# A change to a kernel

A Trainium2 kernel in raw Bass. Each change is traced through the code before it is run; then its result is given, and at the end why.

## The inputs

From the reference program:

~~~python
kernel_name = 'mk_perceiver_d1_seqx_r2_b2b66c'
~~~

The reference program's inputs, by name, type and shape:

~~~text
x: float32 [1, 256, 512]
ctx_1024: float32 [1, 25088, 512]
L0_xattn_Wq: float32 [512, 512]
L0_xattn_Wk: float32 [512, 512]
L0_xattn_Wv: float32 [512, 512]
L0_xattn_Wo: float32 [512, 512]
L0_attn_Wqk: float32 [512, 1024]
L0_attn_bqk: float32 [1024]
L0_attn_Wv: float32 [512, 512]
L0_attn_bv: float32 [512]
L0_attn_Wn: float32 [512, 16]
L0_attn_bn: float32 [16]
L0_attn_Wo: float32 [512, 512]
L0_attn_bo: float32 [512]
L0_ffn_w1_w: float32 [2048, 512]
L0_ffn_w1_s: float32 [2048]
L0_ffn_w2_w: float32 [2048, 512]
L0_ffn_w2_s: float32 [2048]
L0_ffn_h1_w: float32 [2048, 2048]
L0_ffn_h1_s: float32 [2048]
L0_ffn_h2_w: float32 [2048, 2048]
L0_ffn_h2_s: float32 [2048]
L0_ffn_w3_w: float32 [512, 2048]
L0_ffn_w3_s: float32 [512]
~~~

## The kernel

This version passes the check below. Parts that the changes do not touch are left out, as marked.

~~~python
from contextlib import ExitStack
import numpy as np
import concourse.bass as bass
from concourse import mybir
F32 = mybir.dt.float32
F32R = mybir.dt.float32r
I32 = mybir.dt.int32
BF16 = mybir.dt.bfloat16
ALU = mybir.AluOpType
ACT = mybir.ActivationFunctionType
P = 128
L = 256
E = 512
S = 25088
H = 16
D = E // H
# ... lines 17 to 20 left out
HG = P // D
# ... lines 22 to 26 left out
HS = CH // 2
# ... lines 28 to 30 left out
def f32(ap):
    return ap.bitcast(F32)
class Chain:
    def __init__(self, engine, sem):
        self.engine, self.sem, self.n = engine, sem, 0
# ... lines 36 to 40 left out
        self.engine.wait_ge(self.sem, n)
class Layernorm:
    def __init__(self, nc, dve, x, xn, stats, mv, chain, var_ready, sd_ready, done, xn_ready):
        self.nc, self.dve, self.x, self.xn, self.stats, self.mv = nc, dve, x, xn, stats, mv
        self.chain, self.var_ready, self.sd_ready, self.done, self.xn_ready = chain, var_ready, sd_ready, done, xn_ready
    def moments(self, a):
        nc, mv = self.nc, self.mv
        self.chain.wait(self.chain.add(nc.vector.bn_stats(self.stats[:, a, :], self.x[:, a, :])))
        self.chain.wait(self.chain.add(nc.vector.bn_aggr(mv[:, a, 0:2], self.stats[:, a, :])))
        nc.vector.tensor_scalar_add(mv[:, a, 2:3], mv[:, a, 1:2], EPS).then_inc(self.var_ready, 1)
    def normalised(self, a):
        nc, mv = self.nc, self.mv
        self.dve.wait_ge(self.sd_ready, self.done + a + 1)
        self.chain.wait(self.chain.add(nc.vector.reciprocal(mv[:, a, 3:4], mv[:, a, 2:3])))
        nc.vector.tensor_scalar(self.xn[:, a, :], self.x[:, a, :], mv[:, a, 0:1], mv[:, a, 3:4],
                                ALU.subtract, ALU.mult).then_inc(self.xn_ready, 1)
def roots(nc, act, mv, var_ready, sd_ready, done):
    for a in range(LT):
        act.wait_ge(var_ready, done + a + 1)
        nc.scalar.activation(mv[:, a, 2:3], mv[:, a, 2:3], ACT.Sqrt).then_inc(sd_ready, 1)
def table(nc, keep, function):
    one = keep["one"]
    keep["tables"] += 1
    nc.scalar.activation(one[:, keep["tables"]:keep["tables"] + 1], one[:, 0:1], function)
def keep_clock(nc, keep, to, n):
    zeros = keep["zeros"]
    for _ in range(n):
        nc.tensor.matmul(to, zeros[:, 0:P], zeros[:], start=True, stop=True, skip_group_check=True)
def cross_attention(nc, x, ctxT, wqT, wkT, wvT, woT, wqk, wv, bv, wo, w_all, biases, keep):
    ident, x1, qst, next_weights = keep["ident"], keep["x1"], keep["rows"][0], keep["weights"][1]
    with ExitStack() as stack:
        def sb(name, shape, dt=F32):
            return stack.enter_context(nc.sbuf_tensor(name, shape, dt))
        def sem(name):
            return stack.enter_context(nc.semaphore(name))
        first_w = keep["weights"][0][:, :, :, :].rearrange("p a k n -> p (a k n)").rearrange(
            "p (i k h n) -> p i k h n", i=8, k=2, h=2)
        def gap(name, floats):
            sb(name, [P, floats])
        gap("before_x_combos", 64)
        xc = sb("x_combos", [P, 7, 2, 2, HS], F32R)
        gap("before_more_weights", 16)
        more_w = sb("more_weights", [P, 7, 2, 2, HE], F32R)
        wk, wv_c = [first_w[:, i] for i in range(7)], [more_w[:, i] for i in range(7)]
        raw, tmp = sb("ctx_raw", [P, KE, CH]), sb("x_sum", [P, 2, HS])
        gap("before_k_stack", 48)
        kst, kst_f32 = keep["two_types"](stack, "k_stack", [P, 2, 2, HG, 2, HS])
        parts_r, parts = keep["two_types"](stack, "parts", [P, 4, 2, HS])
        kc, vt = parts[:, 0:3], parts[:, 3]
        kr_hi, kr_lo = sb("k_rows_hi", [P, 2, 2, HS], F32R), sb("k_rows_lo", [P, 2, 2, HS], F32R)
        v_r, v = keep["two_types"](stack, "v", [P, 2, TC, E])
        probs = sb("probs", [P, RING_U, HG * L])
        stats, mv = sb("ln_stats", [P, LT, 6]), sb("ln_mv", [P, LT, 4])
        zeros = keep["zeros"]
        piece, bias, bits = next_weights[:, 3, 2:4, :].bitcast(I32), tmp[:].rearrange("p k n -> p (k n)"), keep["bits"]
        oT, wo_sb = v[:, 0, 0:2, :].rearrange("p a n -> p (a n)").rearrange("p (g l) -> p g l", g=G), raw
        def as_rows(ap):
            return ap.rearrange("p a b -> p (a b)").rearrange("p (k n) -> p k n", k=KE)
        wk_raw, wv_raw = as_rows(probs[:, 0:2, :]), as_rows(probs[:, 2:4, :])
        wq_raw = as_rows(probs[:, 6:8, :])
        x_sb = probs[:, 4, :].rearrange("p (a n) -> p a n", a=LT)
        xn = probs[:, 5, :].rearrange("p (a n) -> p a n", a=LT)
        spare = kst_f32[:, 1, :, :, :, :].rearrange("p i j r n -> p (i j r n)")
        wk_sum = spare[:, 0:2048].rearrange("p (i k n) -> p i k n", i=4, k=2)
        xnT = spare[:, 2048:3072].rearrange("p (k l) -> p k l", k=KE)
        wv_sum = probs[:, 4:6, :].rearrange("p a b -> p (a b)").rearrange("p (i k n) -> p i k n", i=4, k=2)
        qr_hi, qr_lo = (parts_r[:, 2 * b:2 * b + 2, :, :].rearrange("p a r n -> p (a r n)") for b in range(2))
        def as_groups(rows):
            return f32(rows).rearrange("p (g l) -> p g l", g=G)
        w21 = v_r[:, 1, :, :].rearrange("p a n -> p (a n)").rearrange("p (w k b n) -> p w k b n", w=2, k=2, b=2)
        sc = [stack.enter_context(nc.psum_tensor(f"sc{i}", [P, HG * L], F32)) for i in range(2)]
        kp = stack.enter_context(nc.psum_tensor("kp", [P, CH], F32))
        vp = stack.enter_context(nc.psum_tensor("vp", [P, E], F32))
        acc = stack.enter_context(nc.psum_tensor("acc", [P, G, L], F32))
        k2, v2 = (p[:].rearrange("p (r n) -> p r n", r=2) for p in (kp, vp))
        k0 = (k2, sc[0][:, 0:CH].rearrange("p (r n) -> p r n", r=2), k2, k2)
        x_loaded, wq_loaded, wo_loaded = sem("x_loaded"), sem("wq_loaded"), sem("wox_loaded")
        wv_loaded, ctx_loaded = sem("wv_loaded"), sem("ctx_loaded")
        wk_loaded, ctx0_loaded = [sem(f"wk_loaded{i}") for i in range(2)], [sem(f"ctx0_loaded{i}") for i in range(2)]
        ident_zero, const_ready, chain = sem("ident_zero"), sem("const_ready"), sem("dve_chain")
# ... lines 121 to 126 stand in the diff
        wk_summed, wv_summed = sem("wk_summed"), sem("wv_summed")
        wk_hi, wv_hi, wk_ready, wv_ready = sem("wk_hi"), sem("wv_hi"), sem("wk_ready"), sem("wv_ready")
        x_step, x_hi, x_ready = sem("x_step"), sem("x_hi"), sem("x_ready")
        k_made, kt_saved, k11_hi, k11_lo = sem("k_made"), sem("kt_saved"), sem("k11_hi"), sem("k11_lo")
        k_sum, k_hi, k_lo = sem("k_sum"), sem("k_hi"), sem("k_lo")
        hi_moved, lo_moved = [sem(f"hi_moved{q}") for q in range(4)], [sem(f"lo_moved{q}") for q in range(4)]
        hi_twice = [sem(f"hi_twice{q}") for q in range(4)]
        x0_hi, x0_ready = sem("x0_hi"), sem("x0_ready")
        k0_made, v0_made, v0_saved = sem("k0_made"), sem("v0_made"), sem("v0_saved")
        v_made, vt_saved, v11_saved, v_sum = sem("v_made"), sem("vt_saved"), sem("v11_saved"), sem("v_sum")
        scores_ready, probs_ready, probs_used = sem("scores_ready"), sem("probs_ready"), sem("probs_used")
        piece_loaded = [sem(f"piece_loaded{i}") for i in range(2)]
        piece_used = sem("piece_used")
        o_saved, o_projected, x1_ready = sem("o_saved"), sem("o_projected"), sem("x1_ready")
        block = stack.enter_context(nc.Block())
        x_rows = x[0].rearrange("(a p) n -> p a n", p=P)
        SCALE = float(D) ** -0.5
        MOVED = HG * 16
        def quarter(w, i, j):
            return w[:, 2 * j:2 * j + 2, HE * i:HE * (i + 1)]
        FIRST_W, COMBOS = ((0, 0), (0, 1), (1, 0), (1, 1)), (6, 3, 4, 7)
        def w_part(w, w_of, lower_left, s, n):
            if n <= 4:
                i, j = FIRST_W[n - 1]
                return quarter(w, i, j), (w_of[0], w_of[1], w21[:, lower_left], w_of[4])[n - 1]
            return s[:, n - 5], w_of[COMBOS[n - 5] - 1]
        X0 = ((0, 0, 1), (1, 0, 2), (0, 1, 6), (1, 1, 7))
        def x0_part(n):
            k, j, slot = X0[n - 1]
            return quarter(raw, j, k), xc[:, slot - 1]
        def x_source(r, i):
            b11, b12, b21, b22 = (quarter(r, j, k) for k in range(2) for j in range(2))
            return (b11, b21, tmp[:], b12, tmp[:], b11, b22)[i - 1]
        QUADRANT = ((0, 0), (1, 0), (1, 1), (0, 1))
        def v_at(par, q):
            i, j = QUADRANT[q]
            return v[:, par, 2 * j:2 * j + 2, HE * i:HE * (i + 1)]
        BY_HALF = [(t, g) for half, groups in enumerate(((0, 1, 2, 3), (2, 3, 0, 1))) for pair in (groups[:2], groups[2:])
                   for t in (2 * half, 2 * half + 1) for g in pair]
        GROUPS_DONE = (2, 3, 0, 1)
        N = TC * G
        PLACE = (4, 5, 2, 3, 6, 7, 8, 0, 1)
        def unit_of(par, n):
            return n + N * (1 - par)
        def place(par, n):
            return PLACE[unit_of(par, n) % RING_U]
        def weighed_of(par, n):
            u = unit_of(par, n)
            before = u - RING_U if u >= RING_U else max(w for w in range(2 * N) if w % RING_U == u) - 2 * N
            return before + 1 - N * (1 - par)
        SUMS = {3: ("t", 3), 4: ("t", 2), 5: ("t", 1), 6: (2, 2), 7: (3, 3)}
        K_PART = {"t": 0, 1: 0, 2: 2, 3: 1}
        LOOPED = (NC - 5) // 2 * 2
        assert LOOPED == UNITS and UNIT == TC * PIECE
        def chunks(engine, one):
            def flags(c):
                return c == 0, c + 1 < NC, c + 2 < NC, False
            one(0, 0, *flags(0))
            with engine.Fori(0, LOOPED // 2) as i:
                one(i * 2 + 1, 1, False, True, True, True)
                one(i * 2 + 2, 0, False, True, True, True)
            for c in range(LOOPED + 1, NC):
                one(c, c % 2, *flags(c))
        @block.sync
        def _(sp):
            for half in range(2):
                at = slice(2 * half, 2 * half + 2)
                sp.dma_start(wk_raw[:, at, :], wkT[:, at, :]).then_inc(wk_loaded[half], 16)
                sp.dma_start(raw[:, at, :], ctxT[0][:, at, :]).then_inc(ctx0_loaded[half], 16)
            sp.wait_ge(wk_loaded[0], 16)
            sp.dma_start(wv_raw, wvT).then_inc(wv_loaded, 16)
            sp.wait_ge(ctx0_loaded[0], 16)
            sp.dma_start(x_sb, x_rows).then_inc(x_loaded, 16)
            sp.wait_ge(wk_loaded[1], 16)
            sp.dma_start(wq_raw, wqT).then_inc(wq_loaded, 16)
            def stack_rows(m, q, free=False):
                i, half = QUADRANT[q]
                to, at = f32(kst[:, half, i, :, :, :]), q % 2
                if q == 0:
                    sp.wait_ge(k11_hi, m + 1)
                else:
                    sp.wait_ge(k_hi, m * 3 + q)
                for j in range(HG):
                    sp.dma_start(to[0:D, j, :, :], f32(kr_hi[D * j:D * (j + 1), at, :, :])).then_inc(hi_moved[q], 16)
                if q == 0:
                    sp.wait_ge(k11_lo, m + 1)
                else:
                    sp.wait_ge(k_lo, m * 3 + q)
                for j in range(HG):
                    sp.dma_start(to[D:2 * D, j, :, :], f32(kr_lo[D * j:D * (j + 1), at, :, :])).then_inc(lo_moved[q], 16)
                if q == 2 and free:
                    sp.wait_ge(scores_ready, m * (TC * G))
                sp.wait_ge(hi_moved[q], m * MOVED + MOVED)
                sp.dma_start(to[2 * D:3 * D], to[0:D]).then_inc(hi_twice[q], 16)
            def stack_queries():
                to = f32(qst[:, :, :, :])
                sp.wait_ge(q_hi, 1)
                for j in range(HG):
                    sp.dma_start(to[0:D, j, :, :], as_groups(qr_hi)[D * j:D * (j + 1)]).then_inc(q_stacked, 16)
                sp.wait_ge(q_lo, 1)
                for j in range(2):
                    sp.dma_start(to[2 * D:3 * D, j, :, :], as_groups(qr_lo)[D * j:D * (j + 1)]).then_inc(q_stacked, 16)
            stack_rows(0, 0)
            stack_rows(0, 1)
            sp.wait_ge(x0_ready, 4)
            sp.dma_start(raw[:], ctxT[1]).then_inc(ctx_loaded, 16)
            stack_queries()
            sp.wait_ge(wk_ready, 8)
            for q in range(2, 4):
                stack_rows(0, q)
            sp.dma_start(x1[:], x_rows).then_inc(x_loaded, 16)
            wn, bqk, bn = biases
            sp.dma_start(keep["wn"][:], wn).then_inc(keep["bias_loaded"], 16)
            sp.dma_start(keep["bqk"][:], bqk).then_inc(keep["bias_loaded"], 16)
            sp.dma_start(keep["bn"][:], bn).then_inc(keep["bias_loaded"], 16)
            def one(c, par, first, k_next, split_next, looped):
                m = c + 1
                if k_next:
                    for q in range(4):
                        stack_rows(m, q, True)
            chunks(sp, one)
            sp.wait_ge(x_ready, 7 * (NC - 1))
            sp.dma_start(wo_sb[:], woT).then_inc(wo_loaded, 16)
            sp.wait_ge(k_made, (NC - 1) * 7)
            sp.dma_start(next_weights[:, 0, :, :], wv).then_inc(keep["wv_loaded"], 16)
            sp.dma_start(next_weights[:, 1, :, :], wqk[:, :, 0:E]).then_inc(keep["wqk_loaded"], 16)
            sp.dma_start(next_weights[:, 2, :, :], wqk[:, :, E:2 * E]).then_inc(keep["wqk_loaded"], 16)
            sp.dma_start(next_weights[:, 3, :, :], wo).then_inc(keep["wo_loaded"], 16)
            sp.dma_start(bias, bv.partition_broadcast(P)).then_inc(bv_loaded, 16)
        @block.gpsimd
        def _(pool):
            nc.gpsimd.memset(keep["one"][:, 0:1], 1.0).then_inc(one_ready, 1)
            nc.gpsimd.memset(zeros[:], 0.0).then_inc(zeros_ready, 1)
            nc.gpsimd.memset(bits[:], 0).then_inc(piece_used, 1)
            nc.gpsimd.memset(ident[:], 0.0).then_inc(ident_zero, 1)
# ... lines 262 to 267 stand in the diff
            table(nc, keep, ACT.Sqrt)
            def queries_from(a):
                act.wait_ge(xnT_made, a + 1)
                nc.scalar.activation(xnT[:, :, a * P:(a + 1) * P], sc[1][:, a * E:(a + 1) * E].rearrange(
                    "p (k l) -> p k l", k=KE), ACT.Copy).then_inc(xnT_ready, 1)
            def sigmoid(c, par, n, at, first):
                t, g = at
                act.wait_ge(scores_ready, c * (TC * G) + (n + 1))
                if not first:
                    act.wait_ge(probs_used, c * N + weighed_of(par, n))
                elif n >= RING_U:
                    act.wait_ge(probs_used, weighed_of(par, n))
                elif t == 0:
                    act.wait_ge(wv_ready if g >= 2 else wk_ready, 8)
                nc.scalar.activation(probs[:, place(par, n), :], sc[g % 2][:], ACT.Sigmoid).then_inc(probs_ready, 1)
            def k_part(m):
                act.wait_ge(k_made, (m - 1) * 7 + 1)
                nc.scalar.activation(kc[:, 0, :, :], k2, ACT.Copy).then_inc(kt_saved, 1)
            def v_part(m):
                act.wait_ge(v_made, (m - 1) * 7 + 1)
                nc.scalar.activation(vt[:], v2, ACT.Copy).then_inc(vt_saved, 1)
            def k_first(m, first=False):
                act.wait_ge(k_made, (m - 1) * 7 + 2)
                if not first:
                    act.wait_ge(hi_moved[2], m * MOVED)
                nc.scalar.activation(kr_hi[:, 0, :, :], k2, ACT.Copy).then_inc(k11_hi, 1)
            def v_first(m, par):
                act.wait_ge(v_made, (m - 1) * 7 + 2)
                nc.scalar.activation(v_at(par, 0), v2, ACT.Copy).then_inc(v11_saved, 1)
            def wk_round(n):
                if n <= 4:
                    act.wait_ge(wk_loaded[FIRST_W[n - 1][1]], 16)
                else:
                    act.wait_ge(wk_summed, n - 4)
                source, to = w_part(wk_raw, wk, 0, wk_sum, n)
                nc.scalar.activation(to[:, :, 0, :], source, ACT.Copy).then_inc(wk_hi, 1)
            def wv_round(n):
                act.wait_ge(wv_loaded, 16)
                if n > 4:
                    act.wait_ge(wv_summed, n - 4)
                source, to = w_part(wv_raw, wv_c, 1, wv_sum, n)
                nc.scalar.activation(to[:, :, 0, :], source, ACT.Copy).then_inc(wv_hi, 1)
            def x0_round(n):
                act.wait_ge(ctx0_loaded[X0[n - 1][0]], 16)
                source, to = x0_part(n)
                nc.scalar.activation(to[:, :, 0, :], source, ACT.Copy).then_inc(x0_hi, 1)
            def k0_part(q):
                act.wait_ge(k0_made, q + 1)
                if q >= 2:
                    act.wait_ge(hi_moved[q - 2], MOVED)
                nc.scalar.activation(kr_hi[:, q % 2, :, :], k0[q], ACT.Copy).then_inc(k_hi if q else k11_hi, 1)
            def v0_part(q):
                act.wait_ge(v0_made, q + 1)
                nc.scalar.activation(v_at(0, q), v2, ACT.Copy).then_inc(v0_saved, 1)
            wk_round(1)
            x0_round(1)
            wk_round(2)
            x0_round(2)
            wk_round(3)
            wk_round(4)
            wv_round(1)
            wv_round(2)
            wv_round(3)
            k0_part(0)
            wv_round(4)
            roots(nc, act, mv, var_ready, sd_ready, 0)
            x0_round(3)
            x0_round(4)
            k0_part(1)
            v0_part(0)
            for a in range(LT):
                queries_from(a)
            table(nc, keep, ACT.Sigmoid)
            v0_part(1)
            for n in range(5, 9):
                wk_round(n)
            for n in range(5, 9):
                wv_round(n)
            act.wait_ge(q_made, 1)
            nc.scalar.activation(qr_hi, sc[0][:], ACT.Copy, scale=SCALE).then_inc(q_hi, 1)
            to = f32(qst[:, :, :, :])
            act.wait_ge(q_hi, 1)
            for j in range(HG):
                nc.scalar.dma_start(to[D:2 * D, j, :, :], as_groups(qr_hi)[D * j:D * (j + 1)]).then_inc(q_stacked, 16)
            k0_part(2)
            act.wait_ge(q_lo, 1)
            for j in range(2, HG):
                nc.scalar.dma_start(to[2 * D:3 * D, j, :, :], as_groups(qr_lo)[D * j:D * (j + 1)]).then_inc(q_stacked, 16)
# ... lines 356 to 390 left out
        def _(dve):
# ... lines 392 to 422 left out
            def wk_rest(n):
                dve.wait_ge(wk_hi, n)
                source, to = w_part(wk_raw, wk, 0, wk_sum, n)
                nc.vector.tensor_tensor(to[:, :, 1, :], source, f32(to[:, :, 0, :]), ALU.subtract).then_inc(wk_ready, 1)
# ... lines 427 to 570 left out
            for a, projected in enumerate((kp, vp)):
                dve.wait_ge(o_projected, a + 1)
                nc.vector.tensor_tensor(x1[:, a, :], x1[:, a, :], projected[:], ALU.add).then_inc(x1_ready, 1)
                dve.wait_ge(x1_ready, a + 1)
                norm.moments(a)
                norm.normalised(a)
                transposed(a)
            dve.wait_ge(bv_loaded, 16)
            for a, made in enumerate((kp, vp)):
                dve.wait_ge(v1_made, a + 1)
                nc.vector.tensor_tensor(keep["v"][:, a, :], made[:], bias, ALU.add).then_inc(v1_ready, 1)
            dve.wait_ge(v1_ready, LT)
        @block.tensor
        def _(pe):
            pe.wait_ge(zeros_ready, 1)
            keep_clock(nc, keep, kp[:], 11)
            for b in range(G * L // 512):
                nc.tensor.matmul(acc[:, 2 * b:2 * b + 2, :], zeros[:, 0:P], zeros[:], start=True, stop=True,
                                 skip_group_check=True)
            def transposed(a):
                pe.wait_ge(xn_ready, a + 1)
                for k in range(KE):
                    last = nc.tensor.transpose(sc[1][:, a * E + k * P:a * E + (k + 1) * P],
                                               xn[:, a, k * P:(k + 1) * P], ident[:])
                last.then_inc(xnT_made, 1)
            TERMS = ((0, 0), (1, 0), (0, 1))
            FRESH = (1, 3, 6)
            def k_product(m, i, first=False, rows=(0, 1)):
                if rows[0] == 1:
                    pass
                elif i == 1 and first:
                    pe.wait_ge(k_lo, 3)
                elif i == 1:
                    pe.wait_ge(k_sum, (m - 1) * 5)
                elif i == 2:
                    pe.wait_ge(kt_saved, m)
                elif i == 3:
                    pe.wait_ge(k11_lo, m + 1)
                elif i > 3:
                    pe.wait_ge(k_sum, (m - 1) * 5 + (i - 3))
                for r in rows:
                    n = 0
                    for a, b in TERMS:
                        for k in range(2):
                            last = nc.tensor.matmul(k2[:, r, :], wk[i - 1][:, k, a, r * P:(r + 1) * P],
                                                    xc[:, i - 1, k, b, :], start=i in FRESH and r == 0 and n == 0,
                                                    stop=r == 1 and n == 5, skip_group_check=True)
                            n += 1
                if rows[-1] == 1:
                    last.then_inc(k_made, 1)
            def v_product(m, i, first=False, rows=(0, 1)):
                if rows[0] == 1:
                    pass
                elif i == 1 and first:
                    pe.wait_ge(v0_saved, 4)
                elif i == 1:
                    pe.wait_ge(v_sum, (m - 1) * 5)
                elif i == 2:
                    pe.wait_ge(vt_saved, m)
                elif i == 3:
                    pe.wait_ge(v11_saved, m)
                elif i > 3:
                    pe.wait_ge(v_sum, (m - 1) * 5 + (i - 3))
                for r in rows:
                    n = 0
                    for a, b in TERMS:
                        for k in range(2):
                            last = nc.tensor.matmul(v2[:, r, :], xc[:, i - 1, k, b, r * P:(r + 1) * P],
                                                    wv_c[i - 1][:, k, a, :], start=i in FRESH and r == 0 and n == 0,
                                                    stop=r == 1 and n == 5, skip_group_check=True)
                            n += 1
                if rows[-1] == 1:
                    last.then_inc(v_made, 1)
            def scores(c, n, order, free):
                t, g = order[n]
                if free:
                    pe.wait_ge(probs_ready, c * (TC * G) + (n - 1))
                if t % 2 == 0 and g % 2 == 0:
                    q = {(0, 0): 0, (0, 2): 1, (2, 2): 2, (2, 0): 3}[t, g]
                    pe.wait_ge(lo_moved[q], c * MOVED + MOVED)
# ... lines 651 to 658 stand in the diff
                    t, g = order[n]
                    if n not in (units[0], N // 2):
                        pass
                    elif first:
                        pe.wait_ge(v0_saved, 2 if t < 2 else 4)
                    elif t < 2:
                        pe.wait_ge(v11_saved, c)
                        pe.wait_ge(v_sum, (c - 1) * 5 + 3)
                    else:
                        pe.wait_ge(v_sum, (c - 1) * 5 + 5)
                    pe.wait_ge(probs_ready, c * N + (n + 1))
                    for j in range(HG):
                        h = g * HG + j
                        last = nc.tensor.matmul(acc[D * j:D * (j + 1), g, :], v[:, par, t, h * D:(h + 1) * D],
                                                probs[:, place(par, n), j * L:(j + 1) * L], start=False, stop=False,
                                                skip_group_check=True)
                    last.then_inc(probs_used, 1)
            W0 = (wk[0], wk[1], w21[:, 0], wk[4]), (wv_c[0], wv_c[1], w21[:, 1], wv_c[4])
            X0_OF = {0: (xc[:, X0[0][2] - 1], xc[:, X0[1][2] - 1]), 1: (xc[:, X0[2][2] - 1], xc[:, X0[3][2] - 1])}
            def k_block(q):
                i, half = QUADRANT[q]
                pe.wait_ge(x0_ready, 1 if q == 0 else 2 * half + 2)
                pe.wait_ge(wk_ready, 1 if q == 0 else 2 * i + 2)
                if q == 2:
                    pe.wait_ge(k11_lo, 1)
                elif q == 3:
                    pe.wait_ge(k_lo, 2)
                n = 0
                for h in range(2):
                    if q == 0 and h == 1:
                        keep_clock(nc, keep, sc[0][:, 0:CH], 4)
                        pe.wait_ge(wk_ready, 2)
                        pe.wait_ge(x0_ready, 2)
                    w, x = W0[0][2 * i + h], X0_OF[half][h]
                    for r in range(2):
                        for a, b in TERMS:
                            for k in range(2):
                                last = nc.tensor.matmul(k0[q][:, r, :], w[:, k, a, r * P:(r + 1) * P], x[:, k, b, :],
                                                        start=n == 0, stop=n == 23, skip_group_check=True)
                                n += 1
                last.then_inc(k0_made, 1)
            def v_block(q):
                i, half = QUADRANT[q]
                pe.wait_ge(wv_ready, 2 * i + 2)
                if q:
                    pe.wait_ge(v0_saved, q)
                n = 0
                for h in range(2):
                    w, x = W0[1][2 * i + h], X0_OF[half][h]
                    for r in range(2):
                        for a, b in TERMS:
                            for k in range(2):
                                last = nc.tensor.matmul(v2[:, r, :], x[:, k, b, r * P:(r + 1) * P], w[:, k, a, :],
                                                        start=n == 0, stop=n == 23, skip_group_check=True)
                                n += 1
                last.then_inc(v0_made, 1)
            k_block(0)
            k_block(1)
            v_block(0)
            pe.wait_ge(const_ready, 1)
            for a in range(LT):
                transposed(a)
            v_block(1)
            pe.wait_ge(wq_loaded, 16)
            pe.wait_ge(xnT_ready, LT)
            pe.wait_ge(k_lo, 1)
            for g in range(G):
                for k in range(KE):
                    last = nc.tensor.matmul(sc[0][:, g * L:(g + 1) * L], wq_raw[:, k, g * P:(g + 1) * P],
                                            xnT[:, k, :], start=k == 0, stop=k == KE - 1)
            last.then_inc(q_made, 1)
            for q in range(2, 4):
                k_block(q)
                v_block(q)
# ... lines 733 to 738 stand in the diff
                def unit(n):
                    scores(c, n, order, not (first and n < 2))
                def pair(p):
                    unit(2 * p)
                    unit(2 * p + 1)
                def keys(i, rows=(0, 1)):
                    if rows[0] == 0:
                        pe.wait_ge(x_ready, c * 7 + i)
                    k_product(m, i, first, rows)
                def values(i, rows=(0, 1)):
                    v_product(m, i, first, rows)
                def keys_around(i, scored, n):
                    keys(i, (0,))
                    scored(n)
                    keys(i, (1,))
                def last_pair(p):
                    scores(m, 2 * p, order, True)
                    scores(m, 2 * p + 1, order, True)
                def ahead_of_last():
                    pair(0)
                    keys(1)
                    pair(1)
                    keys(2)
                    values(1)
                    pair(2)
                    keys(3)
                    pair(3)
                    keys(4)
                    weigh(c, par, range(8), order)
                    for p in range(4, 7):
                        pair(p)
                        keys(p + 1)
                    pair(7)
                    values(2)
                    last_pair(0)
                    weigh(c, par, range(8, N), order)
                    for p in range(1, 5):
                        values(p + 2)
                        last_pair(p)
                    values(7)
                def last():
                    weigh(c, par, range(2), order)
                    pair(5)
                    weigh(c, par, range(2, 6), order)
                    pair(6)
                    weigh(c, par, range(6, 10), order)
                    pair(7)
                    weigh(c, par, range(10, N), order)
                def alone():
                    pair(0)
                    keys(1)
                    values(1)
                    pair(1)
                    keys(2)
                    values(2)
                    pair(2)
                    keys(3)
                    values(3)
                    pair(3)
                    keys(4)
                    values(4)
                    weigh(c, par, range(8), order, first)
                    pair(4)
                    keys(5)
                    values(5)
                    pair(5)
                    keys(6)
                    values(6)
                    pair(6)
                    keys(7)
                    pair(7)
                    values(7)
                    weigh(c, par, range(8, N), order, first)
                def odd():
                    keys_around(1, pair, 0)
                    values(1)
                    pair(1)
                    keys(2)
                    values(2)
                    pair(2)
# ... lines 819 to 897 left out
def self_attention(nc, scales, s3, bo, w_all, keep):
# ... lines 899 to 902 left out
    with ExitStack() as stack:
        def sb(name, shape, dt=F32):
            return stack.enter_context(nc.sbuf_tensor(name, shape, dt))
        def sem(name):
            return stack.enter_context(nc.semaphore(name))
# ... lines 908 to 928 left out
        mask_one, heads_one, heads_step, const_ready = (
# ... lines 930 to 949 left out
        def _(pool):
# ... lines 951 to 954 left out
            nc.gpsimd.affine_select(out=heads[:], in_=heads[:], compare_op=ALU.is_ge, fill=0.0, base=0,
                                    pattern=[[P, G], [1, P]], channel_multiplier=-D).then_inc(heads_step, 1)
            pool.wait_ge(heads_step, 1)
            nc.gpsimd.affine_select(out=heads[:], in_=heads[:], compare_op=ALU.is_ge, fill=0.0, base=D - 1,
                                    pattern=[[-P, G], [-1, P]], channel_multiplier=D).then_inc(const_ready, 1)
            pool.wait_ge(mask_one, 1)
            for at in (0, L):
                nc.gpsimd.affine_select(out=mask[:, at:at + P], in_=mask[:, at:at + P], compare_op=ALU.is_ge,
                                        fill=0.0, base=0, pattern=[[1, P]],
                                        channel_multiplier=-1).then_inc(const_ready, 1)
# ... lines 965 to 984 left out
        def _(dve):
# ... lines 986 to 1010 left out
            dve.wait_ge(const_ready, 3)
# ... lines 1012 to 1047 left out
        def _(pe):
# ... lines 1049 to 1058 left out
            def scores(g):
# ... lines 1060 to 1065 left out
                for j in range(HG):
                    rows = slice(D * j, D * (j + 1))
# ... lines 1068 to 1071 left out
            def weigh(g):
# ... lines 1073 to 1075 left out
                for s in range(LT):
                    for j in range(HG):
                        h = g * HG + j
                        last = nc.tensor.matmul(cx_p[D * j:D * (j + 1), g, s * P:L], v[:, s, h * D:(h + 1) * D],
# ... lines 1080 to 1088 left out
            pe.wait_ge(const_ready, 1)
# ... lines 1090 to 1151 left out
def mlp(nc, w_all, out, keep):
    x2, raw, raw_loaded = keep["x2"], keep["raw"], keep["raw_loaded"]
    w_hi, w_lo, w_rounded, w_split = keep["w_hi"], keep["w_lo"], keep["w_rounded"], keep["w_split"]
    with ExitStack() as stack:
        def sb(name, shape, dt=F32):
            return stack.enter_context(nc.sbuf_tensor(name, shape, dt))
        def sem(name):
            return stack.enter_context(nc.semaphore(name))
# ... lines 1160 to 1167 left out
        py = [stack.enter_context(nc.psum_tensor(f"py{i}", [P, E], F32)) for i in range(LT)]
# ... lines 1169 to 1321 left out
def build(nc, x, ctxT, wqT, wkT, wvT, woT, wqk, bqk, wv, bv, wn, bn, wo, bo,
          w_all, s1, s2, sh1, sh2, s3, out):
    with ExitStack() as stack:
        def sb(name, shape, dt=F32):
            return stack.enter_context(nc.sbuf_tensor(name, shape, dt))
        def sem(name):
            return stack.enter_context(nc.semaphore(name))
# ... lines 1329 to 1391 left out
~~~

## The check

Each version is built for the chip and then run in the instruction-level simulator with its race detector on. The run must end, and the outputs must be finite and agree with the reference within bounds. A version can fail by a data race, a semaphore race, a deadlock, NaN or inf, wrong values, a read of memory that it has not written, or a refusal by the build. The simulator fills memory that was never written with NaN and refuses most reads of bytes that still belong to an earlier tile. The race detector takes semaphore waits and drains, with what follows from them, as order. Queue order serves between TensorE's matmuls and transposes, except in the row-tile case below; on another engine it does not order a compute instruction's write after an earlier compute instruction's read, whatever the distance. It also counts as data races, when nothing orders them, two engines on one PSUM bank and 32-partition quadrant, reads included; two matmuls from different row tiles of one tiling mode into one bank and quadrant; and two Pool instructions in which different Q7 cores both read or both write the same 16 partitions, the cores being counted from each operand's start partition. A wait on an engine's compute instruction covers its earlier compute instructions. Most reads of SBUF or PSUM bytes last written under another tensor's name are refused, padding included.

## Change 1, to the kernel above

~~~diff
--- before.py
+++ after.py
@@ -121,6 +121,7 @@
         var_ready, sd_ready, xn_ready = sem("var_ready"), sem("sd_ready"), sem("xn_ready")
         xnT_made, xnT_ready, q_made = sem("xnT_made"), sem("xnT_ready"), sem("q_made")
         one_ready, zeros_ready = sem("one_ready"), sem("zeros_ready")
+        q_rows_zero, k_rows_zero = sem("q_rows_zero"), [sem(f"k_rows_zero{i}") for i in range(2)]
         xn1_ready, xn1T_made, xn1T_ready = sem("xn1_ready"), sem("xn1T_made"), sem("xn1T_ready")
         bv_loaded, v1_made, v1_ready = sem("bv_loaded"), sem("v1_made"), sem("v1_ready")
         q_hi, q_lo, q_stacked = sem("q_hi"), sem("q_lo"), sem("q_stacked")
@@ -262,6 +263,14 @@
             pool.wait_ge(ident_zero, 1)
             nc.gpsimd.affine_select(out=ident[:], in_=ident[:], compare_op=ALU.not_equal, fill=1.0,
                                     base=0, pattern=[[-1, P]], channel_multiplier=1).then_inc(const_ready, 1)
+            pool.wait_ge(const_ready, 1)
+            nc.gpsimd.memset(f32(qst[3 * D:P, :, :, :]), 0.0).then_inc(q_rows_zero, 1)
+            pool.wait_ge(q_rows_zero, 1)
+            nc.gpsimd.memset(f32(kst[3 * D:P, 0, :, :, :, :]), 0.0).then_inc(k_rows_zero[0], 1)
+            pool.wait_ge(wk_ready, 8)
+            pool.wait_ge(q_made, 1)
+            pool.wait_ge(k_rows_zero[0], 1)
+            nc.gpsimd.memset(f32(kst[3 * D:P, 1, :, :, :, :]), 0.0).then_inc(k_rows_zero[1], 1)
         @block.scalar
         def _(act):
             act.wait_ge(one_ready, 1)
@@ -651,8 +660,8 @@
                     pe.wait_ge(hi_twice[q], c * 16 + 16)
                 for j in range(HG):
                     last = nc.tensor.matmul(sc[g % 2][:, j * L:(j + 1) * L],
-                                            kst[0:3 * D, t // 2, g // 2, j, g % 2, t % 2 * P:(t % 2 + 1) * P],
-                                            qst[0:3 * D, j, g, :], start=True, stop=True)
+                                            kst[:, t // 2, g // 2, j, g % 2, t % 2 * P:(t % 2 + 1) * P],
+                                            qst[:, j, g, :], start=True, stop=True)
                 last.then_inc(scores_ready, 1)
             def weigh(c, par, units, order, first=False):
                 for n in units:
@@ -733,6 +742,9 @@
             for ready in (wk_ready, wv_ready):
                 pe.wait_ge(ready, 8)
             pe.wait_ge(q_stacked, 3 * MOVED)
+            pe.wait_ge(q_rows_zero, 1)
+            for zero in k_rows_zero:
+                pe.wait_ge(zero, 1)
             def one(c, par, first, k_next, split_next, looped):
                 m = c + 1
                 order = BY_HALF
~~~

### Trace

1. The diff, hunk by hunk.
- Hunk 1 adds three semaphores: `q_rows_zero`, `k_rows_zero[0]`, `k_rows_zero[1]`.
- Hunk 2 adds three Pool memsets of 0.0 through `f32(...)` views: `qst[3 * D:P]`, `kst[3 * D:P, 0]`, `kst[3 * D:P, 1]`, with waits on `const_ready`, `q_rows_zero`, `wk_ready`, `q_made`, `k_rows_zero[0]`.
- Hunk 3 widens both operands of the score matmul from partitions `0:3 * D` to all 128; the outputs in `sc[g % 2]` stay as they were.
- Hunk 4 makes TensorE wait for the three new semaphores before the chunk loop.

2. Numbers. `D = 512 // 16 = 32`, so `3 * D:P` is partitions 96 to 127, one whole quadrant. `HG = 4`. `N = 16`, since `range(8, N)` follows `pair(7)`; groups run 0 to 3, so `G = 4` and `TC = 4`. `vp` is `[P, 512]` seen as `r=2`, and `k2` serves alike, so `HS = 256`. One half of `kst` is 2·4·2·256 = 4096 elements per partition; `spare` uses 0:3072 of them, which fits.

3. Semaphores. Three are added; a core has 256. Each new one gets one increment of 1 and is waited on at 1 only. In `cross_attention` the printed lines raise `const_ready` once, at the `affine_select`, so the Pool wait at 1 has one source. `wk_ready` at 8 is already the value `sp`, `act` and `pe` wait for, and `wk_round` runs n = 1 to 8. `q_made` rises once. No wait here can be met by different increments.

4. Deadlock? Pool waits for `wk_ready` 8 and `q_made` 1. `q_made` needs `const_ready`, `wq_loaded`, `xnT_ready`, `k_lo`, all ahead of the new TensorE waits. `wk_ready` 8 needs `wk_hi` 8, from ScalarE lines placed before `act.wait_ge(q_made, 1)`. Neither depends on the new memsets. The Pool block ends with the new lines, directly before `@block.scalar`, so no Pool work is held behind them. TensorE waits after `q_made` was issued. No cycle forms.

5. Neighbours on Pool. The `affine_select` on `ident`, memset one, memset two and memset three are each parted by a wait: `const_ready`, `q_rows_zero`, `k_rows_zero[0]`. The rule on Q7 cores writing the same 16 partitions is thereby met; the earlier `ident` memset is covered by `ident_zero`, and a wait on it covers the memsets before it.

6. Memset of `qst[96:128]`. Printed writers of `qst` are the DMAs into `to[0:D]`, `to[D:2 * D]`, `to[2 * D:3 * D]`: partitions 0 to 95, disjoint from the memset. The first read is the score matmul behind `pe.wait_ge(q_rows_zero, 1)`. What else `keep["rows"][0]` aliases is decided in `build`, left out.

7. Memset of `kst[96:128, 0]`. `stack_rows` writes `to[0:D]`, `to[D:2 * D]`, `to[2 * D:3 * D]` only. `spare` is `kst_f32[:, 1]`, so half 0 has no early tenant. Nothing printed writes partitions 96 to 127 of half 0 again, in chunk 0, a looped chunk or the last; the zeros last.

8. Memset of `kst[96:128, 1]`. These bytes were `wk_sum` (0:2048) and `xnT` (2048:3072), on all 128 partitions. Does the write overtake a reader?
- `xnT` is written by `queries_from`, read by the q matmuls after `pe.wait_ge(xnT_ready, LT)`; the last one raises `q_made`. The Trainium skill, "TensorE: Matmul & The Clock Gate", states that matmuls start and end in program order. `pool.wait_ge(q_made, 1)` closes it.
- `wk_sum` is read by `wk_round(5..8)` on ScalarE and `wk_rest(5..8)` on VectorE. `wk_rest(8)` waits `wk_hi` 8 and raises `wk_ready` to 8; that covers both engines' reads, and `wk_summed` covers the writers before them. `pool.wait_ge(wk_ready, 8)` closes it.
The call order of `wk_rest` lies in lines left out.

9. Tensor names. `spare` was written under `kst_f32`, and the matmul reads under `kst`. For partitions 96 to 127 of half 1, who writes last? The memset covers `kst[3 * D:P, 1, :, :, :, :]`, all 4096 elements, under `kst`, including 3072:4096 that `spare` never touched. Partitions 0 to 95 are rewritten by `stack_rows(0, 2)` (i = 1, half = 1) and `stack_rows(0, 3)` (i = 0, half = 1) through `f32(kst[...])`, unchanged. No byte read is unwritten or foreign.

10. Values. The extra contraction rows are 0.0 in both operands and add 0·0 = 0. Run by hand: n = 0 is (t, g) = (0, 0), reading `kst[:, 0, 0, j, 0, 0:128]` and `qst[:, j, 0, :]`; n = 8 is (2, 2), reading `kst[:, 1, 1, j, 0, 0:128]`; n = 15 is (3, 1), reading `kst[:, 1, 0, j, 1, 128:256]`. All lie in zeroed ranges for partitions 96 up. The scores are unchanged and finite.

11. The matmul's shape. Both operands start at partition 0, contraction 128, output 128 partitions by `L = 256` columns, within one bank. All score matmuls sit at row position 0, as do the neighbouring products into `sc[0]`, so no two row tiles meet in a bank. PSUM waits are untouched.

12. Operand legality. GpSimd memsets SBUF, never PSUM, starting at partition 96 with 32 partitions; dim 0 carries the partitions and the rest is one contiguous run. One question stays: `kst` appears to be the float32r name of the pair, and a compute engine now writes it through a float32 bitcast. Elsewhere ScalarE writes float32r tiles directly (`kr_hi`, `to[:, :, 0, :]`) and only DMAs use the `f32` view as destination. Whether the build demands a float32r writer for a matmul operand, the Trainium skill does not say. `two_types` is defined in lines left out.

13. Pool against VectorE. The Trainium skill, "SBUF — State Buffer", describes the shared port pair as a lock that blocks the later instruction; this costs time and touches no result.

14. Weighing. No race, semaphore fault, cycle, unwritten read or change of value follows from the printed lines. The riskiest new access is the memset of `kst[3 * D:P, 1]` over the former `wk_sum` and `xnT`, closed by `pool.wait_ge(wk_ready, 8)` and `pool.wait_ge(q_made, 1)`, with its reader behind `pe.wait_ge(zero, 1)`. The open risk is a build refusal over the float32 write of step 12, which no printed line establishes; an unseen alias of `qst` ranks below it. The forecast is a pass.

Verdict before the run: it passes the check (chance of passing: 62 in 100).

### Result

The version passed the check. It also gave the right result on a Trainium2 chip.

## Why change 1 passed

A near version failed with a data race:

~~~text
RaceCondition: Serialization hazard (Pool instruction with Q7 core 6 writing SBUF partitions 96-111 then Pool instruction with Q7 core 0 writing SBUF partitions 96-111): the earlier instruction is Pool instruction #10 and engine Pool is only synchronized with Pool instructions through #8 when the current instruction issues; two Q7 cores both reading, or both writing, the same 16 SBUF partitions at the same time can corrupt data and hang the Pool engine (seen on trn2 hardware). Make the Pool engine wait for the earlier instruction's completion before it issues the current one.
Earlier instruction:
[cut]
~~~

From that version to this one:

~~~diff
--- before.py
+++ after.py
@@ -264,9 +264,12 @@
             nc.gpsimd.affine_select(out=ident[:], in_=ident[:], compare_op=ALU.not_equal, fill=1.0,
                                     base=0, pattern=[[-1, P]], channel_multiplier=1).then_inc(const_ready, 1)
+            pool.wait_ge(const_ready, 1)
             nc.gpsimd.memset(f32(qst[3 * D:P, :, :, :]), 0.0).then_inc(q_rows_zero, 1)
-            nc.gpsimd.memset(kst_f32[3 * D:P, 0, :, :, :, :], 0.0).then_inc(k_rows_zero[0], 1)
+            pool.wait_ge(q_rows_zero, 1)
+            nc.gpsimd.memset(f32(kst[3 * D:P, 0, :, :, :, :]), 0.0).then_inc(k_rows_zero[0], 1)
             pool.wait_ge(wk_ready, 8)
             pool.wait_ge(q_made, 1)
-            nc.gpsimd.memset(kst_f32[3 * D:P, 1, :, :, :, :], 0.0).then_inc(k_rows_zero[1], 1)
+            pool.wait_ge(k_rows_zero[0], 1)
+            nc.gpsimd.memset(f32(kst[3 * D:P, 1, :, :, :, :]), 0.0).then_inc(k_rows_zero[1], 1)
         @block.scalar
         def _(act):
~~~

The weakest place was the run of Pool instructions over partitions 96 to 127. The deciding rule comes from the message and the check: two Pool instructions in which different Q7 cores write the same 16 partitions need a wait between them, whatever tensor they write. Cores are counted from the operand's start partition. A write to `ident[:]` starts at 0, so core 6 takes partitions 96-111; a memset of `3 * D:P` starts at 96, so core 0 takes them. That fits the message: core 6, then core 0. The near version lacked `pool.wait_ge(const_ready, 1)`; the pair is likely the `affine_select` on `ident` (#10) and the `qst` memset, since `ident_zero` covers the earlier full-width memsets. On trn2 this has been seen to corrupt data and hang the engine, as the message says; the near version was not run on a chip.

The Trainium skill, "GPSIMD Engine Reference", agrees that consecutive Pool instructions form no barrier between cores. In the kernel before change 1 the `affine_select` was the last Pool line of the block, so nothing followed it.

The memset over `wk_sum` and `xnT` is held by `wk_ready` 8 and `q_made` 1. The move from `kst_f32[...]` to `f32(kst[...])` matches the name the matmul reads; its absence alone was not run. The chip run gave the right result.

The trace in hindsight. The forecast was right. Step 5 decided it, naming the waits between Pool neighbours, though it did not work out the core 6 against core 0 count, and step 14 ranked another access as riskiest. Between the three memsets, all starting at partition 96, the same cores write the same partitions; the need for those two waits was not run. The result settles step 12, the float32 write into `kst` builds, and shows no harm from an alias of `qst` in step 6. Steps 6, 8 and 12 rested on left-out lines; step 2 inferred `N`, `G`, `TC` and `HS`.

To carry over. When a change adds a Pool instruction whose operand starts at another partition than the Pool instruction before it, count the Q7 cores from each start partition, and check for a wait on the earlier one's semaphore, even where the two write different tensors.
